# A change to a kernel

A Trainium2 kernel in Tile for eight cores. Each change is traced through the code before it is run; then its result is given, and at the end why.

## The inputs

From the reference program:

~~~python
kernel_name = 'mk_xattn_seq_d1_seqx_r2_9f31bb'
~~~

The reference program's inputs, by name, type and shape, before any split over the cores:

~~~text
x: bfloat16 [16, 512, 512]
ctx_1024: bfloat16 [16, 512, 512]
L0_xattn_wq: bfloat16 [512, 512]
L0_xattn_wk: bfloat16 [512, 512]
L0_xattn_wv: bfloat16 [512, 512]
L0_xattn_bq: bfloat16 [512]
L0_xattn_bk: bfloat16 [512]
L0_xattn_bv: bfloat16 [512]
L0_xattn_wo: bfloat16 [512, 512]
L0_xattn_bo: bfloat16 [512]
L0_xattn_ln1_g: bfloat16 [512]
L0_xattn_ln1_b: bfloat16 [512]
L0_xattn_ln2_g: bfloat16 [512]
L0_xattn_ln2_b: bfloat16 [512]
L0_xattn_w1: bfloat16 [512, 2048]
L0_xattn_b1: bfloat16 [2048]
L0_xattn_w2: bfloat16 [2048, 512]
L0_xattn_b2: bfloat16 [512]
~~~

## The kernel

This version passes the check below.

~~~python
from contextlib import ExitStack
import ml_dtypes
import numpy as np
import concourse.bass as bass
import concourse.tile as tile
from concourse import mybir
from concourse.libnrt import PhysicalAddress, get_dma_mask_from_physical
from concourse.replica_groups import logical_to_physical_core_id
BF = mybir.dt.bfloat16
F32 = mybir.dt.float32
ACT = mybir.ActivationFunctionType
ALU = mybir.AluOpType
W = "L0_xattn_"
B, S, D, H, HD, FF = 2, 512, 512, 16, 32, 2048
NEG = -1e30
EPS = 1e-5
SCALE = 1.0 / 32.0 ** 0.5
def input_shard_spec():
    s = (("core_a", "core_b", "hbm"), None, None)
    return {"x": s, "ctx_1024": s}
def _tables():
    p = np.arange(128)
    t = np.zeros((128, 4 * 128 + 512), np.float32)
    t[:, 0:128] = np.eye(128)
    for r in range(4):
        t[32 * r, 128:256] = -1.0
        t[32 * r, 256:384] = -1.0
        for i in range(26):
            d = p - 5 * i
            t[32 * r + 1 + i, 128:256] = np.where(d < 0, 0.0, 2.0 ** (25.0 * np.clip(d, 0, 5)))
            t[:, 384 + 32 * r + 1 + i] = np.where((d >= 0) & (d < 5), -(2.0 ** (-25.0 * np.clip(d, 0, 4) - 10)), 0.0)
    t[:, 512:1024] = np.where(np.arange(512)[None, :] <= p[:, None] + 384, 0.0, NEG)
    return t.astype(ml_dtypes.bfloat16)
def _send_all(tc, every, mine, store):
    n = len(mine)
    with tc.collective(replica_groups=[list(range(8))], shared_outs=[e[:] for e in every], sems=n) as cc:
        for arm in tc.SwitchCoreId([mybir.EngineType.Pool, mybir.EngineType.SP], n=128):
            rank = arm.logical % 8
            base = arm.logical - rank
            dst = logical_to_physical_core_id(base, arm.node_id_4)
            pa = PhysicalAddress.from_phys(dst, node_id=arm.node_id_4)
            if rank == 0:
                cc.wait_entry_barrier(synchronizes=[e[:] for e in every])
                cnt = 0
                for r in range(1, 8):
                    src = logical_to_physical_core_id(base + r, arm.node_id_4)
                    cnt += get_dma_mask_from_physical(src, dst).bit_count()
                for i in range(n):
                    cc.wait_inc(cc.sems[i], cnt, acquire=[every[i][:]])
                    store(i)
            else:
                mask = get_dma_mask_from_physical(int(arm) % 128, dst)
                for i in range(n):
                    cc.remote_dma(every[i][:, rank - 1, :], mine[i][:], remote_sem=cc.sems[i],
                                  pid=pa.pnc, routing_id=pa.rid, dma_engine_mask=mask)
def kernel(tc, ins, outs):
    nc = tc.nc
    out = outs[0]
    x_in, c_in = ins["x"], ins["ctx_1024"]
    w = lambda n: ins[W + n]
    P = 128
    with ExitStack() as st:
        def pool(name, bufs=1, **kw):
            return st.enter_context(tc.tile_pool(name=name, bufs=bufs, **kw))
        const = pool("const")
        wts = pool("wts")
        work = pool("work", 2)
        ps_att = pool("ps_att", 2, space=bass.MemoryType.PSUM)
        ps_mm = pool("ps_mm", 2, space=bass.MemoryType.PSUM)
        ps_pv = pool("ps_pv", 1, space=bass.MemoryType.PSUM)
        ps_tr = pool("ps_tr", 1, space=bass.MemoryType.PSUM)
        mine = [const.tile([P, D], BF, name=f"mine{i}") for i in range(8)]
        x2 = [[const.tile([P, D], F32, name=f"x2_{b}_{t}") for t in range(4)] for b in range(B)]
        early = st.enter_context(ExitStack())
        acts = early.enter_context(tc.tile_pool(name="acts", bufs=1))
        ppool = early.enter_context(tc.tile_pool(name="probs", bufs=2))
        ctx_t, x_t = [], []
        for b in range(B):
            ctx_t.append(acts.tile([P, 4, D], BF, name=f"ctx{b}"))
            x_t.append(acts.tile([P, 4, D], BF, name=f"xin{b}"))
        tok = lambda ap, b: ap[b].rearrange("(t p) d -> p t d", p=P)
        wk_t = acts.tile([P, 4, D], BF, name="wk")
        wq_t = acts.tile([P, 4, D], BF, name="wq")
        wv_t = acts.tile([P, 4, D], BF, name="wv")
        wo_t = wts.tile([P, 4, D], BF, name="wo")
        w1_t = wts.tile([P, 4, FF], BF, name="w1")
        w2_t = wts.tile([P, 16, D], BF, name="w2")
        kxn = lambda ap: ap.rearrange("(k p) n -> p k n", p=P)
        nc.sync.dma_start(out=ctx_t[0][:], in_=tok(c_in, 0))
        nc.sync.dma_start(out=x_t[0][:], in_=tok(x_in, 0))
        nc.sync.dma_start(out=wk_t[:], in_=kxn(w("wk")))
        nc.sync.dma_start(out=wq_t[:], in_=kxn(w("wq")))
        vecs = const.tile([40, P], BF, name="vecs")
        row = 0
        for n, r in (("bq", 4), ("bk", 4), ("ln1_g", 4), ("ln1_b", 4), ("ln2_g", 4), ("ln2_b", 4), ("b1", 16)):
            nc.scalar.dma_start(out=vecs[row:row + r, :], in_=w(n).rearrange("(r p) -> r p", p=P))
            row += r
        nc.sync.dma_start(out=wv_t[:], in_=kxn(w("wv")))
        bvb = const.tile([P, D], BF, name="bvb")
        bob = const.tile([P, D], BF, name="bob")
        b2b = const.tile([P, D], BF, name="b2b")
        nc.sync.dma_start(out=bvb[:], in_=w("bv")[:].partition_broadcast(P))
        nc.sync.dma_start(out=ctx_t[1][:], in_=tok(c_in, 1))
        nc.sync.dma_start(out=x_t[1][:], in_=tok(x_in, 1))
        nc.sync.dma_start(out=wo_t[:], in_=kxn(w("wo")))
        nc.sync.dma_start(out=bob[:], in_=w("bo")[:].partition_broadcast(P))
        nc.sync.dma_start(out=b2b[:], in_=w("b2")[:].partition_broadcast(P))
        nc.sync.dma_start(out=w1_t[:], in_=kxn(w("w1")))
        nc.sync.dma_start(out=w2_t[:], in_=kxn(w("w2")))
        tab = nc.inline_tensor(_tables(), name="attn_tables")
        consts = const.tile([P, 4 * P + 512], BF, name="consts")
        nc.gpsimd.dma_start(out=consts[:], in_=tab[:])
        ident, umask, negsel = (consts[:, i * P:(i + 1) * P] for i in range(3))
        vcols = consts[:, 3 * P:4 * P]
        cmask = consts[:, 4 * P:4 * P + 512]
        mhalf = const.tile([P, 4], F32, name="mhalf")
        nc.gpsimd.memset(mhalf[:], -0.5)
        mx = [const.tile([P, 4, P], BF, name=f"mx{i}") for i in range(2)]
        for t in mx:
            for q in range(4):
                nc.vector.tensor_copy(t[:, q, :], vcols)
        vps = ps_tr.tile([P, 1024], BF, name="tr")
        nc.tensor.transpose(vps[:, 0:40], vecs[:], ident[0:40, 0:40])
        vec = const.tile([P, 40], F32, name="vec")
        nc.vector.tensor_copy(vec[:], vps[:, 0:40])
        V_BQ, V_BK, V_G1, V_B1, V_G2, V_B2, V_FF = 0, 4, 8, 12, 16, 20, 24
        vcol = lambda base, i: vec[:, base + i:base + i + 1]
        vt = [acts.tile([P, 4, H, HD + 1], BF, name=f"v{b}") for b in range(B)]
        for b in range(B):
            nc.gpsimd.memset(vt[b][:, :, :, HD:HD + 1], 1.0)
        def layernorm(srcs, dsts, eng):
            mv = work.tile([P, 4, 2], F32, name="mv", bufs=3)
            for t in range(4):
                s6 = work.tile([P, 6], F32, name="s6", bufs=4)
                nc.vector.bn_stats(out=s6[:], in_=srcs[t])
                nc.vector.bn_aggr(out=mv[:, t, :], in_=s6[:])
            ve = work.tile([P, 4], F32, name="ve", bufs=3)
            nc.vector.tensor_scalar(out=ve[:], in0=mv[:, :, 1], scalar1=EPS, scalar2=None, op0=ALU.add)
            rstd = work.tile([P, 4], F32, name="rstd", bufs=3)
            nc.gpsimd.tensor_tensor(out=rstd[:], in0=ve[:], in1=mhalf[:], op=ALU.pow)
            nmr = work.tile([P, 4], F32, name="nmr", bufs=3)
            nc.vector.scalar_tensor_tensor(out=nmr[:], in0=mv[:, :, 0], scalar=-1.0, in1=rstd[:],
                                           op0=ALU.mult, op1=ALU.mult)
            for t in range(4):
                eng.tensor_scalar(out=dsts[t], in0=srcs[t], scalar1=rstd[:, t:t + 1], scalar2=nmr[:, t:t + 1],
                                  op0=ALU.mult, op1=ALU.add)
        def transpose512(srcs):
            ps = ps_tr.tile([P, 1024], BF, name="tr")
            for t in range(4):
                nc.tensor.transpose(ps[:, t * P:(t + 1) * P], srcs[t], ident)
            return ps[:, 0:512]
        def affine_evac(dst, src, scale, bias):
            nc.scalar.activation(out=dst, in_=src, func=ACT.Identity, scale=scale, bias=bias)
        def proj_inputs(b):
            ctxT = [acts.tile([P, S], BF, name="ctxT", bufs=5) for _ in range(4)]
            for c in range(4):
                ps = transpose512([ctx_t[b][:, t, c * P:(c + 1) * P] for t in range(4)])
                nc.scalar.copy(out=ctxT[c][:], in_=ps)
            xn = [acts.tile([P, D], BF, name="xn", bufs=5) for _ in range(4)]
            layernorm([x_t[b][:, t, :] for t in range(4)], [t[:] for t in xn], nc.vector if b == 0 else nc.gpsimd)
            xT = [acts.tile([P, S], BF, name="xT", bufs=5) for _ in range(4)]
            for c in range(4):
                ps = transpose512([xn[t][:, c * P:(c + 1) * P] for t in range(4)])
                affine_evac(xT[c][:], ps, vcol(V_G1, c), vcol(V_B1, c))
            for t in range(4):
                nc.gpsimd.tensor_tensor(out=x2[b][t][:], in0=x_t[b][:, t, :], in1=bob[:], op=ALU.add)
            return ctxT, xT
        def proj_qk(wt, srcT, c, bias, name):
            ps = ps_mm.tile([P, 512], F32, name="mm")
            for k in range(4):
                nc.tensor.matmul(ps[:], lhsT=wt[:, k, c * P:(c + 1) * P], rhs=srcT[k][:], start=k == 0, stop=k == 3)
            dst = acts.tile([P, S], BF, name=name, bufs=5)
            nc.scalar.activation(out=dst[:], in_=ps[:], func=ACT.Identity, bias=bias, scale=1.0)
            return dst
        def proj_v(b, ctxT):
            for t in range(4):
                ps = ps_mm.tile([P, 512], F32, name="mm")
                for k in range(4):
                    nc.tensor.matmul(ps[:], lhsT=ctxT[k][:, t * P:(t + 1) * P], rhs=wv_t[:, k, :],
                                     start=k == 0, stop=k == 3)
                nc.vector.tensor_tensor(out=vt[b][:, t, :, 0:HD], in0=ps[:].rearrange("p (h e) -> p h e", h=H),
                                        in1=bvb[:].rearrange("p (h e) -> p h e", h=H), op=ALU.add)
        KOFF = [0, 512, 896, 1152]
        def attn_max(idx, qT, kT):
            m = mx[idx % 2]
            for qt in range(4):
                n = (qt + 1) * P
                for pr in range(2):
                    ps = ps_att.tile([P, 2, 512], F32, name="att")
                    for j in range(2):
                        r = 2 * pr + j
                        nc.tensor.matmul(ps[:, j, 0:n], lhsT=qT[32 * r:32 * r + 32, qt * P:(qt + 1) * P],
                                         rhs=kT[32 * r:32 * r + 32, 0:n], start=True, stop=True)
                    for j in range(2):
                        r = 2 * pr + j
                        junk = acts.tile([P, 512], BF, name="junk", bufs=2)
                        nc.vector.tensor_tensor_reduce(
                            out=junk[:, 0:n], in0=ps[:, j, 0:n], in1=cmask[:, 384 - qt * P:384 - qt * P + n],
                            scale=1.0, scalar=-3e38, op0=ALU.add, op1=ALU.max,
                            accum_out=m[:, qt, 32 * r:32 * r + 1])
            ps = transpose512([m[:, t, :] for t in range(4)])
            mT = acts.tile([P, S], BF, name="mT", bufs=2)
            nc.scalar.copy(out=mT[:], in_=ps)
            return mT
        def attn_probs(qT, kT, mT):
            pt = [ppool.tile([P, 2, 1280], BF, name=f"pt{pr}", bufs=2) for pr in range(2)]
            for kt in range(4):
                n = S - kt * P
                for pr in range(2):
                    ps = ps_att.tile([P, 2, 512], F32, name="att")
                    for j in range(2):
                        r = 2 * pr + j
                        rows = slice(32 * r, 32 * r + 32)
                        nc.tensor.matmul(ps[:, j, 0:n], lhsT=kT[rows, kt * P:(kt + 1) * P],
                                         rhs=qT[rows, kt * P:S], start=True, stop=False)
                    for j in range(2):
                        r = 2 * pr + j
                        rows = slice(32 * r, 32 * r + 32)
                        nc.tensor.matmul(ps[:, j, 0:P], lhsT=umask[rows, :], rhs=mT[rows, kt * P:(kt + 1) * P],
                                         start=False, stop=n == P)
                        if n > P:
                            nc.tensor.matmul(ps[:, j, P:n], lhsT=negsel[rows, :], rhs=mT[rows, (kt + 1) * P:S],
                                             start=False, stop=True)
                    dst = pt[pr][:, :, KOFF[kt]:KOFF[kt] + n]
                    nc.scalar.activation(out=dst, in_=ps[:, :, 0:n], func=ACT.Exp, scale=SCALE)
            return pt
        def attn_pv(b, g, pt, oT):
            osb = [acts.tile([P, P], BF, name="osb", bufs=8) for _ in range(4)]
            for half in range(2):
                ps = ps_pv.tile([P, 2, 4, HD + 1], F32, name="pv")
                for q2 in range(2):
                    qt = 2 * half + q2
                    for r in range(4):
                        for kt in range(qt + 1):
                            o = KOFF[kt] + (qt - kt) * P
                            nc.tensor.matmul(ps[:, q2, r, :], lhsT=pt[r // 2][:, r % 2, o:o + P],
                                             rhs=vt[b][:, kt, 4 * g + r, :], start=kt == 0, stop=kt == qt)
                rec = work.tile([P, 2, 4], F32, name="rec", bufs=4)
                nc.vector.reciprocal(out=rec[:], in_=ps[:, :, :, HD])
                for q2 in range(2):
                    nc.vector.tensor_tensor(
                        out=osb[2 * half + q2][:].rearrange("p (h e) -> p h e", h=4),
                        in0=ps[:, q2, :, 0:HD], in1=rec[:, q2, :].unsqueeze(2).to_broadcast([P, 4, HD]),
                        op=ALU.mult)
            ps = transpose512([o[:] for o in osb])
            nc.scalar.copy(out=oT[g][:], in_=ps)
        def out_proj(b, oT):
            for t in range(4):
                ps = ps_mm.tile([P, 512], F32, name="mm")
                for g in range(4):
                    nc.tensor.matmul(ps[:], lhsT=oT[g][:, t * P:(t + 1) * P], rhs=wo_t[:, g, :],
                                     start=g == 0, stop=g == 3)
                nc.vector.tensor_tensor(out=x2[b][t][:], in0=ps[:], in1=x2[b][t][:], op=ALU.add)
            h = [work.tile([P, D], BF, name="h", bufs=4) for _ in range(4)]
            layernorm([t[:] for t in x2[b]], [t[:] for t in h], nc.gpsimd)
            hT = [work.tile([P, S], BF, name="hT", bufs=8) for _ in range(4)]
            for c in range(4):
                ps = transpose512([h[t][:, c * P:(c + 1) * P] for t in range(4)])
                affine_evac(hT[c][:], ps, vcol(V_G2, c), vcol(V_B2, c))
            for t in range(4):
                nc.gpsimd.tensor_tensor(out=x2[b][t][:], in0=x2[b][t][:], in1=b2b[:], op=ALU.add)
            return hT
        def ffn(b, hT, after):
            gt = []
            for f in range(16):
                ps = ps_mm.tile([P, 512], F32, name="mm")
                for c in range(4):
                    nc.tensor.matmul(ps[:], lhsT=w1_t[:, c, f * P:(f + 1) * P], rhs=hT[c][:],
                                     start=c == 0, stop=c == 3)
                gf = work.tile([P, S], BF, name="gf", bufs=18)
                nc.scalar.activation(out=gf[:], in_=ps[:], func=ACT.Gelu, bias=vcol(V_FF, f), scale=1.0)
                gt.append(gf)
            for t in range(4):
                ps = ps_mm.tile([P, 512], F32, name="mm")
                for f in range(16):
                    nc.tensor.matmul(ps[:], lhsT=gt[f][:, t * P:(t + 1) * P], rhs=w2_t[:, f, :],
                                     start=f == 0, stop=f == 15)
                nc.vector.tensor_tensor(out=mine[b * 4 + t][:], in0=ps[:], in1=x2[b][t][:], op=ALU.add)
        hTs = []
        for b in range(B):
            ctxT, xT = proj_inputs(b)
            oT = [work.tile([P, S], BF, name="oT", bufs=8) for _ in range(4)]
            kq = []
            for g in range(4):
                kT = proj_qk(wk_t, ctxT, g, vcol(V_BK, g), "kT")
                qT = proj_qk(wq_t, xT, g, vcol(V_BQ, g), "qT")
                mT = attn_max(4 * b + g, qT, kT)
                if g == 0:
                    proj_v(b, ctxT)
                pt = attn_probs(qT, kT, mT)
                attn_pv(b, g, pt, oT)
            hTs.append(out_proj(b, oT))
        early.close()
        land = pool("land", reuse_waits="tile")
        every = [land.tile([P, 7, D], BF, name=f"every{i}") for i in range(8)]
        for b in range(B):
            ffn(b, hTs[b], None)
        ov = out.rearrange("(r b) (t p) d -> b t p r d", b=B, p=P)
        def store(i):
            o = ov[i // 4, i % 4]
            nc.sync.dma_start(out=o[:, 0:1, :], in_=mine[i][:].unsqueeze(1))
            nc.sync.dma_start(out=o[:, 1:8, :], in_=every[i][:])
        _send_all(tc, every, mine, store)
~~~

## The check

Each version is built for the chip and then run in the instruction-level simulator with its race detector on. The run must end, and the outputs must be finite and agree with the reference within bounds. A version can fail by a data race, a semaphore race, a deadlock, NaN or inf, wrong values, a read of memory that it has not written, or a refusal by the build. The simulator fills memory that was never written with NaN and refuses most reads of bytes that still belong to an earlier tile. Tile gives a tile its slot at its first write; tiles of one tag take their slots in the order in which the code first writes them, while other ready work may be reordered; a deadlock over slots is found when the kernel is built. The race detector takes semaphore waits and drains, with what follows from them, as order. Queue order serves between TensorE's matmuls and transposes, except in the row-tile case below; on another engine it does not order a compute instruction's write after an earlier compute instruction's read, whatever the distance. It also counts as data races, when nothing orders them, two engines on one PSUM bank and 32-partition quadrant, reads included; two matmuls from different row tiles of one tiling mode into one bank and quadrant; and two Pool instructions in which different Q7 cores both read or both write the same 16 partitions, the cores being counted from each operand's start partition. A wait on an engine's compute instruction covers its earlier compute instructions. Most reads of SBUF or PSUM bytes last written under another tensor's name are refused, padding included.

## Change 1, to the kernel above

~~~diff
--- before.py
+++ after.py
@@ -1,3 +1,4 @@
+from collections import deque
 from contextlib import ExitStack
 import ml_dtypes
 import numpy as np
@@ -15,21 +16,27 @@
 NEG = -1e30
 EPS = 1e-5
 SCALE = 1.0 / 32.0 ** 0.5
+SHIFT = 416.0
+SUM_LO, SUM_HI = 1e-33, 1e36
 def input_shard_spec():
     s = (("core_a", "core_b", "hbm"), None, None)
     return {"x": s, "ctx_1024": s}
 def _tables():
     p = np.arange(128)
-    t = np.zeros((128, 4 * 128 + 512), np.float32)
+    t = np.zeros((128, 5 * 128 + 512), np.float32)
     t[:, 0:128] = np.eye(128)
     for r in range(4):
-        t[32 * r, 128:256] = -1.0
-        t[32 * r, 256:384] = -1.0
+        for c in (128, 256):
+            t[32 * r, c:c + 128] = -1.0
+            t[32 * r + 27, c:c + 128] = SHIFT
+        t[:, 384 + 32 * r + 27] = 1.0
         for i in range(26):
             d = p - 5 * i
             t[32 * r + 1 + i, 128:256] = np.where(d < 0, 0.0, 2.0 ** (25.0 * np.clip(d, 0, 5)))
-            t[:, 384 + 32 * r + 1 + i] = np.where((d >= 0) & (d < 5), -(2.0 ** (-25.0 * np.clip(d, 0, 4) - 10)), 0.0)
-    t[:, 512:1024] = np.where(np.arange(512)[None, :] <= p[:, None] + 384, 0.0, NEG)
+            v = np.where((d >= 0) & (d < 5), -(2.0 ** (-25.0 * np.clip(d, 0, 4) - 10)), 0.0)
+            t[:, 384 + 32 * r + 1 + i] = v
+            t[32 * r + 1 + i, 512:640] = v
+    t[:, 640:1152] = np.where(np.arange(512)[None, :] <= p[:, None] + 384, 0.0, NEG)
     return t.astype(ml_dtypes.bfloat16)
 def _send_all(tc, every, mine, store):
     n = len(mine)
@@ -59,47 +66,47 @@
     x_in, c_in = ins["x"], ins["ctx_1024"]
     w = lambda n: ins[W + n]
     P = 128
+    PE, ACTE, DVE = mybir.EngineType.PE, mybir.EngineType.Activation, mybir.EngineType.DVE
     with ExitStack() as st:
         def pool(name, bufs=1, **kw):
             return st.enter_context(tc.tile_pool(name=name, bufs=bufs, **kw))
         const = pool("const")
-        wts = pool("wts")
         work = pool("work", 2)
-        ps_att = pool("ps_att", 2, space=bass.MemoryType.PSUM)
+        ps_att = pool("ps_att", 1, space=bass.MemoryType.PSUM)
         ps_mm = pool("ps_mm", 2, space=bass.MemoryType.PSUM)
         ps_pv = pool("ps_pv", 1, space=bass.MemoryType.PSUM)
         ps_tr = pool("ps_tr", 1, space=bass.MemoryType.PSUM)
         mine = [const.tile([P, D], BF, name=f"mine{i}") for i in range(8)]
         x2 = [[const.tile([P, D], F32, name=f"x2_{b}_{t}") for t in range(4)] for b in range(B)]
-        early = st.enter_context(ExitStack())
-        acts = early.enter_context(tc.tile_pool(name="acts", bufs=1))
-        ppool = early.enter_context(tc.tile_pool(name="probs", bufs=2))
-        ctx_t, x_t = [], []
-        for b in range(B):
-            ctx_t.append(acts.tile([P, 4, D], BF, name=f"ctx{b}"))
-            x_t.append(acts.tile([P, 4, D], BF, name=f"xin{b}"))
+        wo_t = const.tile([P, 4, D], BF, name="wo")
+        w1_t = const.tile([P, 4, FF], BF, name="w1")
+        w2_t = const.tile([P, 16, D], BF, name="w2")
+        attn_st = st.enter_context(ExitStack())
+        ap_ = attn_st.enter_context(tc.tile_pool(name="attn", bufs=1))
+        raw_st = attn_st.enter_context(ExitStack())
+        raw = raw_st.enter_context(tc.tile_pool(name="raw", bufs=1, side="right"))
         tok = lambda ap, b: ap[b].rearrange("(t p) d -> p t d", p=P)
-        wk_t = acts.tile([P, 4, D], BF, name="wk")
-        wq_t = acts.tile([P, 4, D], BF, name="wq")
-        wv_t = acts.tile([P, 4, D], BF, name="wv")
-        wo_t = wts.tile([P, 4, D], BF, name="wo")
-        w1_t = wts.tile([P, 4, FF], BF, name="w1")
-        w2_t = wts.tile([P, 16, D], BF, name="w2")
         kxn = lambda ap: ap.rearrange("(k p) n -> p k n", p=P)
-        nc.sync.dma_start(out=ctx_t[0][:], in_=tok(c_in, 0))
-        nc.sync.dma_start(out=x_t[0][:], in_=tok(x_in, 0))
-        nc.sync.dma_start(out=wk_t[:], in_=kxn(w("wk")))
-        nc.sync.dma_start(out=wq_t[:], in_=kxn(w("wq")))
+        ctx_t = [raw.tile([P, 4, D], BF, name=f"ctx{b}") for b in range(B)]
+        x_t = [raw.tile([P, 4, D], BF, name=f"xin{b}") for b in range(B)]
+        wk_t, wq_t, wv_t = (raw.tile([P, 4, D], BF, name=n) for n in ("wk", "wq", "wv"))
+        consts = const.tile([P, 5 * P + 512], BF, name="consts")
         vecs = const.tile([40, P], BF, name="vecs")
-        row = 0
-        for n, r in (("bq", 4), ("bk", 4), ("ln1_g", 4), ("ln1_b", 4), ("ln2_g", 4), ("ln2_b", 4), ("b1", 16)):
-            nc.scalar.dma_start(out=vecs[row:row + r, :], in_=w(n).rearrange("(r p) -> r p", p=P))
-            row += r
-        nc.sync.dma_start(out=wv_t[:], in_=kxn(w("wv")))
-        bvb = const.tile([P, D], BF, name="bvb")
         bob = const.tile([P, D], BF, name="bob")
         b2b = const.tile([P, D], BF, name="b2b")
-        nc.sync.dma_start(out=bvb[:], in_=w("bv")[:].partition_broadcast(P))
+        tab = nc.inline_tensor(_tables(), name="attn_tables")
+        nc.scalar.dma_start(out=consts[:, 0:P], in_=tab[:, 0:P])
+        for h in range(2):
+            nc.sync.dma_start(out=x_t[0][:, 2 * h:2 * h + 2, :], in_=tok(x_in, 0)[:, 2 * h:2 * h + 2, :])
+            nc.scalar.dma_start(out=ctx_t[0][:, 2 * h:2 * h + 2, :], in_=tok(c_in, 0)[:, 2 * h:2 * h + 2, :])
+        nc.sync.dma_start(out=wk_t[:], in_=kxn(w("wk")))
+        row = 0
+        for n, r in (("bq", 4), ("bv", 4), ("ln1_g", 4), ("ln1_b", 4), ("ln2_g", 4), ("ln2_b", 4), ("b1", 16)):
+            nc.gpsimd.dma_start(out=vecs[row:row + r, :], in_=w(n).rearrange("(r p) -> r p", p=P))
+            row += r
+        nc.sync.dma_start(out=wq_t[:], in_=kxn(w("wq")))
+        nc.sync.dma_start(out=consts[:, P:], in_=tab[:, P:])
+        nc.sync.dma_start(out=wv_t[:], in_=kxn(w("wv")))
         nc.sync.dma_start(out=ctx_t[1][:], in_=tok(c_in, 1))
         nc.sync.dma_start(out=x_t[1][:], in_=tok(x_in, 1))
         nc.sync.dma_start(out=wo_t[:], in_=kxn(w("wo")))
@@ -107,194 +114,346 @@
         nc.sync.dma_start(out=b2b[:], in_=w("b2")[:].partition_broadcast(P))
         nc.sync.dma_start(out=w1_t[:], in_=kxn(w("w1")))
         nc.sync.dma_start(out=w2_t[:], in_=kxn(w("w2")))
-        tab = nc.inline_tensor(_tables(), name="attn_tables")
-        consts = const.tile([P, 4 * P + 512], BF, name="consts")
-        nc.gpsimd.dma_start(out=consts[:], in_=tab[:])
-        ident, umask, negsel = (consts[:, i * P:(i + 1) * P] for i in range(3))
-        vcols = consts[:, 3 * P:4 * P]
-        cmask = consts[:, 4 * P:4 * P + 512]
+        ident, umask, negsel, vcols, vT = (consts[:, i * P:(i + 1) * P] for i in range(5))
+        cmask = consts[:, 5 * P:5 * P + 512]
         mhalf = const.tile([P, 4], F32, name="mhalf")
         nc.gpsimd.memset(mhalf[:], -0.5)
-        mx = [const.tile([P, 4, P], BF, name=f"mx{i}") for i in range(2)]
-        for t in mx:
-            for q in range(4):
-                nc.vector.tensor_copy(t[:, q, :], vcols)
-        vps = ps_tr.tile([P, 1024], BF, name="tr")
-        nc.tensor.transpose(vps[:, 0:40], vecs[:], ident[0:40, 0:40])
-        vec = const.tile([P, 40], F32, name="vec")
-        nc.vector.tensor_copy(vec[:], vps[:, 0:40])
-        V_BQ, V_BK, V_G1, V_B1, V_G2, V_B2, V_FF = 0, 4, 8, 12, 16, 20, 24
-        vcol = lambda base, i: vec[:, base + i:base + i + 1]
-        vt = [acts.tile([P, 4, H, HD + 1], BF, name=f"v{b}") for b in range(B)]
+        negc = const.tile([P, 1], F32, name="negc")
+        nc.gpsimd.memset(negc[:], -SHIFT * SCALE)
+        ones = const.tile([P, 1], BF, name="ones")
+        nc.gpsimd.memset(ones[:], 1.0)
+        vt = [ap_.tile([P, 4, H, HD + 1], BF, name=f"v{b}") for b in range(B)]
         for b in range(B):
             nc.gpsimd.memset(vt[b][:, :, :, HD:HD + 1], 1.0)
-        def layernorm(srcs, dsts, eng):
-            mv = work.tile([P, 4, 2], F32, name="mv", bufs=3)
-            for t in range(4):
-                s6 = work.tile([P, 6], F32, name="s6", bufs=4)
-                nc.vector.bn_stats(out=s6[:], in_=srcs[t])
-                nc.vector.bn_aggr(out=mv[:, t, :], in_=s6[:])
-            ve = work.tile([P, 4], F32, name="ve", bufs=3)
-            nc.vector.tensor_scalar(out=ve[:], in0=mv[:, :, 1], scalar1=EPS, scalar2=None, op0=ALU.add)
-            rstd = work.tile([P, 4], F32, name="rstd", bufs=3)
-            nc.gpsimd.tensor_tensor(out=rstd[:], in0=ve[:], in1=mhalf[:], op=ALU.pow)
-            nmr = work.tile([P, 4], F32, name="nmr", bufs=3)
-            nc.vector.scalar_tensor_tensor(out=nmr[:], in0=mv[:, :, 0], scalar=-1.0, in1=rstd[:],
-                                           op0=ALU.mult, op1=ALU.mult)
-            for t in range(4):
-                eng.tensor_scalar(out=dsts[t], in0=srcs[t], scalar1=rstd[:, t:t + 1], scalar2=nmr[:, t:t + 1],
-                                  op0=ALU.mult, op1=ALU.add)
-        def transpose512(srcs):
-            ps = ps_tr.tile([P, 1024], BF, name="tr")
-            for t in range(4):
-                nc.tensor.transpose(ps[:, t * P:(t + 1) * P], srcs[t], ident)
-            return ps[:, 0:512]
-        def affine_evac(dst, src, scale, bias):
-            nc.scalar.activation(out=dst, in_=src, func=ACT.Identity, scale=scale, bias=bias)
-        def proj_inputs(b):
-            ctxT = [acts.tile([P, S], BF, name="ctxT", bufs=5) for _ in range(4)]
-            for c in range(4):
-                ps = transpose512([ctx_t[b][:, t, c * P:(c + 1) * P] for t in range(4)])
-                nc.scalar.copy(out=ctxT[c][:], in_=ps)
-            xn = [acts.tile([P, D], BF, name="xn", bufs=5) for _ in range(4)]
-            layernorm([x_t[b][:, t, :] for t in range(4)], [t[:] for t in xn], nc.vector if b == 0 else nc.gpsimd)
-            xT = [acts.tile([P, S], BF, name="xT", bufs=5) for _ in range(4)]
-            for c in range(4):
-                ps = transpose512([xn[t][:, c * P:(c + 1) * P] for t in range(4)])
-                affine_evac(xT[c][:], ps, vcol(V_G1, c), vcol(V_B1, c))
+        mx = [const.tile([P, P], BF, name=f"mx{i}") for i in range(2)]
+        mxs = ap_.tile([P, 4, P], BF, name="mxs")
+        vec = const.tile([P, 40], F32, name="vec")
+        V_BQ, V_BV, V_G1, V_B1, V_G2, V_B2, V_FF = 0, 4, 8, 12, 16, 20, 24
+        vcol = lambda base, i: vec[:, base + i:base + i + 1]
+        recs = [const.tile([P, 8, 8], F32, name=f"recs{b}") for b in range(B)]
+        kT = [[ap_.tile([P, S], BF, name=f"kT{b}{g}") for g in range(4)] for b in range(B)]
+        qT = [[ap_.tile([P, S], BF, name=f"qT{b}{g}") for g in range(4)] for b in range(B)]
+        oT = [[const.tile([P, S], BF, name=f"oT{b}{g}") for g in range(4)] for b in range(B)]
+        def ln_tile(src, dst, key, eng):
+            s6 = work.tile([P, 6], F32, name="s6", bufs=4)
+            mv = work.tile([P, 2], F32, name="mv", bufs=4)
+            nc.vector.bn_stats(out=s6[:], in_=src)
+            nc.vector.bn_aggr(out=mv[:], in_=s6[:])
+            rstd = work.tile([P, 1], F32, name="rstd", bufs=4)
+            nc.vector.tensor_scalar(out=rstd[:], in0=mv[:, 1:2], scalar1=EPS, scalar2=None, op0=ALU.add)
+            nc.gpsimd.tensor_tensor(out=rstd[:], in0=rstd[:], in1=mhalf[:, 0:1], op=ALU.pow)
+            eng.tensor_scalar(out=dst, in0=src, scalar1=mv[:, 0:1], scalar2=rstd[:], op0=ALU.subtract, op1=ALU.mult)
+        def transpose4(srcs, ps_pool, tag):
+            ps = ps_pool.tile([P, 1024], BF, name=tag)
+            for t, s in enumerate(srcs):
+                nc.tensor.transpose(ps[:, t * P:(t + 1) * P], s, ident)
+            return ps[:, 0:len(srcs) * P]
+        def affine(eng, dst, src, scale, bias):
+            if eng is nc.scalar:
+                nc.scalar.activation(out=dst, in_=src, func=ACT.Identity, scale=scale, bias=bias)
+            else:
+                eng.tensor_scalar(out=dst, in0=src, scalar1=scale, scalar2=bias, op0=ALU.mult, op1=ALU.add)
+        def copy(eng, dst, src):
+            if eng is nc.scalar:
+                nc.scalar.copy(out=dst, in_=src)
+            else:
+                eng.tensor_copy(out=dst, in_=src)
+        ctxT = [[raw.tile([P, S], BF, name=f"ctxT{c}", bufs=2) for c in range(4)] for b in range(B)]
+        xT = [[raw.tile([P, S], BF, name=f"xT{c}", bufs=2) for c in range(4)] for b in range(B)]
+        xn = [[raw.tile([P, D], BF, name=f"xn{t}", bufs=1) for t in range(4)] for b in range(B)]
+        spare = [(ps_tr, "tr"), (ps_mm, "mm"), (ps_pv, "pv"), (ps_mm, "mm")]
+        def tr_ctx(b, c, where, eng):
+            ps = transpose4([ctx_t[b][:, t, c * P:(c + 1) * P] for t in range(4)], *where)
+            copy(eng, ctxT[b][c][:], ps)
+        def ln_x(b, eng):
+            for t in range(4):
+                ln_tile(x_t[b][:, t, :], xn[b][t][:], "x", eng)
             for t in range(4):
                 nc.gpsimd.tensor_tensor(out=x2[b][t][:], in0=x_t[b][:, t, :], in1=bob[:], op=ALU.add)
-            return ctxT, xT
-        def proj_qk(wt, srcT, c, bias, name):
+        def tr_x(b, c, where, eng):
+            ps = transpose4([xn[b][t][:, c * P:(c + 1) * P] for t in range(4)], *where)
+            affine(eng, xT[b][c][:], ps, vcol(V_G1, c), vcol(V_B1, c))
+        def gemm(lhs, rhs, n=4):
             ps = ps_mm.tile([P, 512], F32, name="mm")
-            for k in range(4):
-                nc.tensor.matmul(ps[:], lhsT=wt[:, k, c * P:(c + 1) * P], rhs=srcT[k][:], start=k == 0, stop=k == 3)
-            dst = acts.tile([P, S], BF, name=name, bufs=5)
-            nc.scalar.activation(out=dst[:], in_=ps[:], func=ACT.Identity, bias=bias, scale=1.0)
-            return dst
-        def proj_v(b, ctxT):
-            for t in range(4):
-                ps = ps_mm.tile([P, 512], F32, name="mm")
-                for k in range(4):
-                    nc.tensor.matmul(ps[:], lhsT=ctxT[k][:, t * P:(t + 1) * P], rhs=wv_t[:, k, :],
-                                     start=k == 0, stop=k == 3)
-                nc.vector.tensor_tensor(out=vt[b][:, t, :, 0:HD], in0=ps[:].rearrange("p (h e) -> p h e", h=H),
-                                        in1=bvb[:].rearrange("p (h e) -> p h e", h=H), op=ALU.add)
-        KOFF = [0, 512, 896, 1152]
-        def attn_max(idx, qT, kT):
-            m = mx[idx % 2]
+            for k in range(n):
+                nc.tensor.matmul(ps[:], lhsT=lhs(k), rhs=rhs(k), start=k == 0, stop=k == n - 1)
+            return ps
+        def proj_k(b, g):
+            ps = gemm(lambda k: wk_t[:, k, g * P:(g + 1) * P], lambda k: ctxT[b][k][:])
+            jk = work.tile([P, P], BF, name="jk")
+            km = work.tile([P, 1], F32, name="km")
+            nc.vector.tensor_scalar(out=jk[:], in0=ps[:, 0:P], scalar1=-1.0 / P, scalar2=0.0, op0=ALU.mult, op1=ALU.add,
+                                    accum_out=km[:])
+            nc.vector.tensor_scalar(out=kT[b][g][:], in0=ps[:], scalar1=km[:], scalar2=None, op0=ALU.add)
+        def proj_q(b, g):
+            ps = gemm(lambda k: wq_t[:, k, g * P:(g + 1) * P], lambda k: xT[b][k][:])
+            nc.scalar.activation(out=qT[b][g][:], in_=ps[:], func=ACT.Identity, bias=vcol(V_BQ, g), scale=1.0)
+        def proj_v(b, t):
+            ps = gemm(lambda k: ctxT[b][k][:, t * P:(t + 1) * P], lambda k: wv_t[:, k, :])
+            nc.vector.tensor_copy(out=vt[b][:, t, :, 0:HD], in_=ps[:].rearrange("p (h e) -> p h e", h=H))
+        rows = [slice(32 * r, 32 * r + 32) for r in range(4)]
+        N_OF = [512, 384, 256, 128]
+        def scores(ps, off, b, g, kt):
+            for r in range(4):
+                nc.tensor.matmul(ps[:, r, off:off + N_OF[kt]], lhsT=kT[b][g][rows[r], kt * P:(kt + 1) * P],
+                                 rhs=qT[b][g][rows[r], kt * P:S], start=True, stop=False)
+        def first_scores(ps, off, b, g):
+            for r in range(4):
+                nc.tensor.matmul(ps[:, r, off:off + P], lhsT=qT[b][g][rows[r], 0:P], rhs=kT[b][g][rows[r], 0:P],
+                                 start=True, stop=True)
+            for r in range(4):
+                jm = work.tile([P, P], BF, name="jm")
+                nc.vector.tensor_tensor_reduce(out=jm[:], in0=ps[:, r, off:off + P], in1=cmask[:, 384:512], scale=1.0,
+                                               scalar=-3e38, op0=ALU.add, op1=ALU.max,
+                                               accum_out=mx[g % 2][:, 32 * r:32 * r + 1])
+        def wall(ps, off, rhs, stop=True):
+            for r in range(4):
+                nc.tensor.matmul(ps[:, r, off:off + P], lhsT=umask[rows[r], :], rhs=rhs[rows[r], :],
+                                 start=False, stop=stop)
+        def expo(ps, n, name):
+            pt = ap_.tile([P, 4, n], BF, name=name, bufs=2)
+            nc.scalar.activation(out=pt[:], in_=ps[:, :, 0:n], func=ACT.Exp, scale=SCALE, bias=negc[:])
+            return pt
+        quads = [(b, g) for b in range(B) for g in range(4)]
+        pts = [[None] * 3 for _ in quads]
+        mTs = [None] * 8
+        osb = [None] * 8
+        def max_T(G):
+            ps = transpose4([mx[G % 2][:]], ps_tr, "tr")
+            mTs[G] = work.tile([P, P], BF, name="mT")
+            nc.vector.tensor_copy(out=mTs[G][:], in_=ps)
+        def sec_first(G):
+            ps = ps_att.tile([P, 4, 512], F32, name="att")
+            first_scores(ps, 0, *quads[G])
+        def sec_a(G):
+            ps = ps_att.tile([P, 4, 512], F32, name="att")
+            scores(ps, 0, *quads[G], 0)
+            wall(ps, 0, mTs[G])
+            pts[G][0] = expo(ps, 512, "ptA")
+        def sec_b(G):
+            ps = ps_att.tile([P, 4, 512], F32, name="att")
+            scores(ps, 0, *quads[G], 1)
+            wall(ps, 0, vT)
+            if G + 1 < 8:
+                first_scores(ps, 384, *quads[G + 1])
+            pts[G][1] = expo(ps, 384, "ptB")
+        def sec_c(G):
+            ps = ps_att.tile([P, 4, 512], F32, name="att")
+            scores(ps, 0, *quads[G], 2)
+            wall(ps, 0, vT)
+            scores(ps, 256, *quads[G], 3)
+            wall(ps, 256, vT)
+            pts[G][2] = expo(ps, 384, "ptC")
+        def pt_block(p, r, qt, kt):
+            if kt < 2:
+                return p[kt][:, r, (qt - kt) * P:(qt - kt + 1) * P]
+            return p[2][:, r, (qt - 2) * P:(qt - 1) * P] if kt == 2 else p[2][:, r, 256:384]
+        def pv(b, g, p, ob, half, rec):
+            ps = ps_pv.tile([P, 2, 4, HD + 1], F32, name="pv")
+            for q2 in range(2):
+                qt = 2 * half + q2
+                for r in range(4):
+                    for kt in range(qt + 1):
+                        nc.tensor.matmul(ps[:, q2, r, :], lhsT=pt_block(p, r, qt, kt), rhs=vt[b][:, kt, 4 * g + r, :],
+                                         start=kt == 0, stop=kt == qt)
+            pv_ = ps[:].rearrange("p a b e -> p (a b) e")
+            nc.vector.reciprocal(out=rec, in_=pv_[:, :, HD])
+            nc.vector.tensor_tensor(out=ob[:, 2 * half:2 * half + 2, :].rearrange("p a (h e) -> p (a h) e", h=4),
+                                    in0=pv_[:, :, 0:HD], in1=rec.unsqueeze(2).to_broadcast([P, 8, HD]), op=ALU.mult)
+        def do_pv(G, half):
+            b, g = quads[G]
+            if half == 0:
+                osb[G] = ap_.tile([P, 4, P], BF, name="osb", bufs=2)
+            pv(b, g, pts[G], osb[G], half, recs[b][:, 2 * g + half, :])
+        def out_T(b, g, ob):
+            ps = transpose4([ob[:, t, :] for t in range(4)], ps_tr, "tr")
+            nc.vector.tensor_scalar(out=oT[b][g][:], in0=ps, scalar1=vcol(V_BV, g), scalar2=None, op0=ALU.add)
+        def do_out_T(G):
+            out_T(*quads[G], osb[G])
+        def exact_quad(b, g):
             for qt in range(4):
                 n = (qt + 1) * P
-                for pr in range(2):
-                    ps = ps_att.tile([P, 2, 512], F32, name="att")
-                    for j in range(2):
-                        r = 2 * pr + j
-                        nc.tensor.matmul(ps[:, j, 0:n], lhsT=qT[32 * r:32 * r + 32, qt * P:(qt + 1) * P],
-                                         rhs=kT[32 * r:32 * r + 32, 0:n], start=True, stop=True)
-                    for j in range(2):
-                        r = 2 * pr + j
-                        junk = acts.tile([P, 512], BF, name="junk", bufs=2)
-                        nc.vector.tensor_tensor_reduce(
-                            out=junk[:, 0:n], in0=ps[:, j, 0:n], in1=cmask[:, 384 - qt * P:384 - qt * P + n],
-                            scale=1.0, scalar=-3e38, op0=ALU.add, op1=ALU.max,
-                            accum_out=m[:, qt, 32 * r:32 * r + 1])
-            ps = transpose512([m[:, t, :] for t in range(4)])
-            mT = acts.tile([P, S], BF, name="mT", bufs=2)
-            nc.scalar.copy(out=mT[:], in_=ps)
-            return mT
-        def attn_probs(qT, kT, mT):
-            pt = [ppool.tile([P, 2, 1280], BF, name=f"pt{pr}", bufs=2) for pr in range(2)]
-            for kt in range(4):
-                n = S - kt * P
-                for pr in range(2):
-                    ps = ps_att.tile([P, 2, 512], F32, name="att")
-                    for j in range(2):
-                        r = 2 * pr + j
-                        rows = slice(32 * r, 32 * r + 32)
-                        nc.tensor.matmul(ps[:, j, 0:n], lhsT=kT[rows, kt * P:(kt + 1) * P],
-                                         rhs=qT[rows, kt * P:S], start=True, stop=False)
-                    for j in range(2):
-                        r = 2 * pr + j
-                        rows = slice(32 * r, 32 * r + 32)
-                        nc.tensor.matmul(ps[:, j, 0:P], lhsT=umask[rows, :], rhs=mT[rows, kt * P:(kt + 1) * P],
-                                         start=False, stop=n == P)
-                        if n > P:
-                            nc.tensor.matmul(ps[:, j, P:n], lhsT=negsel[rows, :], rhs=mT[rows, (kt + 1) * P:S],
-                                             start=False, stop=True)
-                    dst = pt[pr][:, :, KOFF[kt]:KOFF[kt] + n]
-                    nc.scalar.activation(out=dst, in_=ps[:, :, 0:n], func=ACT.Exp, scale=SCALE)
-            return pt
-        def attn_pv(b, g, pt, oT):
-            osb = [acts.tile([P, P], BF, name="osb", bufs=8) for _ in range(4)]
+                ps = ps_att.tile([P, 4, 512], F32, name="att")
+                for r in range(4):
+                    nc.tensor.matmul(ps[:, r, 0:n], lhsT=qT[b][g][rows[r], qt * P:(qt + 1) * P],
+                                     rhs=kT[b][g][rows[r], 0:n], start=True, stop=True)
+                for r in range(4):
+                    jl = work.tile([P, 512], BF, name="jl", bufs=1)
+                    nc.vector.tensor_tensor_reduce(
+                        out=jl[:, 0:n], in0=ps[:, r, 0:n], in1=cmask[:, 384 - qt * P:384 - qt * P + n],
+                        scale=1.0, scalar=-3e38, op0=ALU.add, op1=ALU.max, accum_out=mxs[:, qt, 32 * r:32 * r + 1])
+            mT = work.tile([P, S], BF, name="mTs", bufs=1)
+            nc.vector.tensor_copy(out=mT[:], in_=transpose4([mxs[:, t, :] for t in range(4)], ps_tr, "tr"))
+            p = []
+            for kts in ((0,), (1,), (2, 3)):
+                ps = ps_att.tile([P, 4, 512], F32, name="att")
+                off = 0
+                for kt in kts:
+                    scores(ps, off, b, g, kt)
+                    wall(ps, off, mT[:, kt * P:(kt + 1) * P], stop=kt == 3)
+                    if kt < 3:
+                        for r in range(4):
+                            nc.tensor.matmul(ps[:, r, off + P:off + N_OF[kt]], lhsT=negsel[rows[r], :],
+                                             rhs=mT[rows[r], (kt + 1) * P:S], start=False, stop=True)
+                    off += N_OF[kt]
+                p.append(expo(ps, off, "pt" + "ABC"[kts[0]]))
+            ob = ap_.tile([P, 4, P], BF, name="osb", bufs=2)
             for half in range(2):
-                ps = ps_pv.tile([P, 2, 4, HD + 1], F32, name="pv")
-                for q2 in range(2):
-                    qt = 2 * half + q2
-                    for r in range(4):
-                        for kt in range(qt + 1):
-                            o = KOFF[kt] + (qt - kt) * P
-                            nc.tensor.matmul(ps[:, q2, r, :], lhsT=pt[r // 2][:, r % 2, o:o + P],
-                                             rhs=vt[b][:, kt, 4 * g + r, :], start=kt == 0, stop=kt == qt)
-                rec = work.tile([P, 2, 4], F32, name="rec", bufs=4)
-                nc.vector.reciprocal(out=rec[:], in_=ps[:, :, :, HD])
-                for q2 in range(2):
-                    nc.vector.tensor_tensor(
-                        out=osb[2 * half + q2][:].rearrange("p (h e) -> p h e", h=4),
-                        in0=ps[:, q2, :, 0:HD], in1=rec[:, q2, :].unsqueeze(2).to_broadcast([P, 4, HD]),
-                        op=ALU.mult)
-            ps = transpose512([o[:] for o in osb])
-            nc.scalar.copy(out=oT[g][:], in_=ps)
-        def out_proj(b, oT):
-            for t in range(4):
-                ps = ps_mm.tile([P, 512], F32, name="mm")
+                rec = work.tile([P, 8], F32, name="rec")
+                pv(b, g, p, ob, half, rec[:])
+            out_T(b, g, ob)
+        def flag(b):
+            r = recs[b][:].rearrange("p a b -> p (a b)")
+            t1 = work.tile([P, 64], F32, name="t1", bufs=1)
+            t2 = work.tile([P, 64], F32, name="t2", bufs=1)
+            bad = work.tile([P, 1], BF, name="bad", bufs=1)
+            nc.vector.tensor_scalar(out=t1[:], in0=r, scalar1=1.0 / SUM_HI, scalar2=None, op0=ALU.is_lt)
+            nc.vector.scalar_tensor_tensor(out=t2[:], in0=r, scalar=1.0 / SUM_LO, in1=t1[:], op0=ALU.is_gt, op1=ALU.add,
+                                           accum_out=bad[:])
+            ps = ps_tr.tile([P, 512], F32, name="tr")
+            nc.tensor.matmul(ps[0:1, 0:1], lhsT=bad[:], rhs=ones[:], start=True, stop=True)
+            fl = work.tile([1, 1], mybir.dt.int32, name="fl")
+            nc.vector.tensor_copy(fl[:], ps[0:1, 0:1])
+            return fl
+        def fallback(b, fl):
+            v = nc.values_load(fl[0:1, 0:1], engines=[PE, ACTE, DVE], min_val=0, max_val=128 * 64)
+            with tc.If(v != 0, preferred_fallthrough_block=False, name=f"exact{b}"):
                 for g in range(4):
-                    nc.tensor.matmul(ps[:], lhsT=oT[g][:, t * P:(t + 1) * P], rhs=wo_t[:, g, :],
-                                     start=g == 0, stop=g == 3)
-                nc.vector.tensor_tensor(out=x2[b][t][:], in0=ps[:], in1=x2[b][t][:], op=ALU.add)
-            h = [work.tile([P, D], BF, name="h", bufs=4) for _ in range(4)]
-            layernorm([t[:] for t in x2[b]], [t[:] for t in h], nc.gpsimd)
-            hT = [work.tile([P, S], BF, name="hT", bufs=8) for _ in range(4)]
-            for c in range(4):
-                ps = transpose512([h[t][:, c * P:(c + 1) * P] for t in range(4)])
-                affine_evac(hT[c][:], ps, vcol(V_G2, c), vcol(V_B2, c))
-            for t in range(4):
-                nc.gpsimd.tensor_tensor(out=x2[b][t][:], in0=x2[b][t][:], in1=b2b[:], op=ALU.add)
-            return hT
-        def ffn(b, hT, after):
-            gt = []
+                    exact_quad(b, g)
+        hT = [[const.tile([P, S], BF, name=f"hT{c}", bufs=1) for c in range(4)] for b in range(B)]
+        hn = [None, None]
+        def out_proj(b, t):
+            if t == 0:
+                hn[b] = [work.tile([P, D], BF, name="h", bufs=4) for _ in range(4)]
+            ps = gemm(lambda g: oT[b][g][:, t * P:(t + 1) * P], lambda g: wo_t[:, g, :])
+            nc.vector.tensor_tensor(out=x2[b][t][:], in0=ps[:], in1=x2[b][t][:], op=ALU.add)
+            ln_tile(x2[b][t][:], hn[b][t][:], "h", nc.vector if t % 2 else nc.gpsimd)
+            nc.gpsimd.tensor_tensor(out=x2[b][t][:], in0=x2[b][t][:], in1=b2b[:], op=ALU.add)
+        def tr_h(b, c, where, eng):
+            ps = transpose4([hn[b][t][:, c * P:(c + 1) * P] for t in range(4)], *where)
+            affine(eng, hT[b][c][:], ps, vcol(V_G2, c), vcol(V_B2, c))
+        gts = [[None] * 16 for _ in range(B)]
+        def ffn1(b, f):
+            ps = gemm(lambda c: w1_t[:, c, f * P:(f + 1) * P], lambda c: hT[b][c][:])
+            gf = late.tile([P, S], BF, name="gf", bufs=20)
+            nc.scalar.activation(out=gf[:], in_=ps[:], func=ACT.Gelu, bias=vcol(V_FF, f), scale=1.0)
+            gts[b][f] = gf
+        acc = {}
+        def ffn2(b, t, part):
+            if part == 0:
+                acc[b, t] = ps_mm.tile([P, 512], F32, name="mm")
+            ps = acc[b, t]
+            for f in range(4 * part, 4 * part + 4):
+                nc.tensor.matmul(ps[:], lhsT=gts[b][f][:, t * P:(t + 1) * P], rhs=w2_t[:, f, :],
+                                 start=f == 0, stop=f == 15)
+            if part == 3:
+                nc.vector.tensor_tensor(out=mine[b * 4 + t][:], in0=ps[:], in1=x2[b][t][:], op=ALU.add)
+        fill = deque()
+        done = set()
+        def put(key, fn, *a):
+            fill.append((key, fn, a))
+        def pump(n):
+            for _ in range(min(n, len(fill))):
+                key, fn, a = fill.popleft()
+                fn(*a)
+                done.add(key)
+        def ensure(key):
+            while key not in done:
+                pump(1)
+        with tc.manual_schedule(engines={PE}):
+            ln_x(0, nc.vector)
+            for c in range(4):
+                tr_ctx(0, c, spare[c], nc.scalar)
+            vps = ps_tr.tile([P, 1024], BF, name="tr")
+            nc.tensor.transpose(vps[:, 0:40], vecs[:], ident[0:40, 0:40])
+            nc.scalar.copy(out=vec[:], in_=vps[:, 0:40])
+            for t in mx:
+                nc.vector.tensor_copy(t[:], vcols)
+            for q in range(4):
+                nc.gpsimd.tensor_copy(mxs[:, q, :], vcols)
+            proj_k(0, 0)
+            for c in range(4):
+                tr_x(0, c, spare[c], nc.scalar)
+            proj_q(0, 0)
+            proj_k(0, 1)
+            sec_first(0)
+            proj_q(0, 1)
+            max_T(0)
+            proj_v(0, 0)
+            for t in range(1, 4):
+                put(f"v0{t}", proj_v, 0, t)
+            for g in (2, 3):
+                put(f"k0{g}", proj_k, 0, g)
+                put(f"q0{g}", proj_q, 0, g)
+            ln_x(1, nc.gpsimd)
+            for c in range(4):
+                put(f"c{c}", tr_ctx, 1, c, spare[0], nc.vector)
+            for c in range(4):
+                put(f"x{c}", tr_x, 1, c, spare[0], nc.scalar)
+            for g in range(4):
+                put(f"k1{g}", proj_k, 1, g)
+                put(f"q1{g}", proj_q, 1, g)
+            for t in range(4):
+                put(f"v1{t}", proj_v, 1, t)
+            def quad(G, n):
+                b, g = quads[G]
+                sec_a(G)
+                if G:
+                    do_pv(G - 1, 1)
+                pump(n)
+                if G < 7:
+                    ensure("q%d%d" % quads[G + 1]) if G else None
+                sec_b(G)
+                if G:
+                    do_out_T(G - 1)
+                pump(n)
+                sec_c(G)
+                if G < 7:
+                    max_T(G + 1)
+                if g == 0:
+                    ensure(f"v{b}3")
+                do_pv(G, 0)
+                pump(n)
+            for G in range(4):
+                quad(G, 1)
+            ensure("q10")
+            quad(4, 1)
+            fl = flag(0)
+            pump(3)
+            fallback(0, fl)
+            for t in range(4):
+                out_proj(0, t)
+            pump(100)
+            raw_st.close()
+            late = st.enter_context(tc.tile_pool(name="late", bufs=1, side="right", reuse_waits="tile"))
+            for c in range(4):
+                tr_h(0, c, spare[c % 2], nc.scalar)
             for f in range(16):
-                ps = ps_mm.tile([P, 512], F32, name="mm")
-                for c in range(4):
-                    nc.tensor.matmul(ps[:], lhsT=w1_t[:, c, f * P:(f + 1) * P], rhs=hT[c][:],
-                                     start=c == 0, stop=c == 3)
-                gf = work.tile([P, S], BF, name="gf", bufs=18)
-                nc.scalar.activation(out=gf[:], in_=ps[:], func=ACT.Gelu, bias=vcol(V_FF, f), scale=1.0)
-                gt.append(gf)
-            for t in range(4):
-                ps = ps_mm.tile([P, 512], F32, name="mm")
-                for f in range(16):
-                    nc.tensor.matmul(ps[:], lhsT=gt[f][:, t * P:(t + 1) * P], rhs=w2_t[:, f, :],
-                                     start=f == 0, stop=f == 15)
-                nc.vector.tensor_tensor(out=mine[b * 4 + t][:], in0=ps[:], in1=x2[b][t][:], op=ALU.add)
-        hTs = []
-        for b in range(B):
-            ctxT, xT = proj_inputs(b)
-            oT = [work.tile([P, S], BF, name="oT", bufs=8) for _ in range(4)]
-            kq = []
-            for g in range(4):
-                kT = proj_qk(wk_t, ctxT, g, vcol(V_BK, g), "kT")
-                qT = proj_qk(wq_t, xT, g, vcol(V_BQ, g), "qT")
-                mT = attn_max(4 * b + g, qT, kT)
-                if g == 0:
-                    proj_v(b, ctxT)
-                pt = attn_probs(qT, kT, mT)
-                attn_pv(b, g, pt, oT)
-            hTs.append(out_proj(b, oT))
-        early.close()
-        land = pool("land", reuse_waits="tile")
-        every = [land.tile([P, 7, D], BF, name=f"every{i}") for i in range(8)]
-        for b in range(B):
-            ffn(b, hTs[b], None)
+                ffn1(0, f)
+            for t in range(4):
+                for p in range(4):
+                    put(f"f2{t}{p}", ffn2, 0, t, p)
+            for G in range(5, 8):
+                quad(G, 1)
+            do_pv(7, 1)
+            pump(1)
+            do_out_T(7)
+            fl = flag(1)
+            pump(3)
+            fallback(1, fl)
+            for t in range(4):
+                out_proj(1, t)
+            pump(100)
+            attn_st.close()
+            land = st.enter_context(tc.tile_pool(name="land", bufs=1, reuse_waits="tile"))
+            every = [land.tile([P, 7, D], BF, name=f"every{i}") for i in range(8)]
+            for c in range(4):
+                tr_h(1, c, spare[c % 2], nc.scalar)
+            for f in range(16):
+                ffn1(1, f)
+            for t in range(4):
+                for p in range(4):
+                    ffn2(1, t, p)
         ov = out.rearrange("(r b) (t p) d -> b t p r d", b=B, p=P)
         def store(i):
             o = ov[i // 4, i % 4]
~~~

### Trace

1. Hunks in diff order.
- `_tables`: 1152 columns. Row 32r+27 holds 416 in umask/negsel, column 32r+27 of vcols holds 1.0, and a new block `vT` is added.
- Pools: `ps_att` goes to one slot. The weights move to `const`. `attn` opens on the left and `raw` on the right.
- Loads: x, ctx and consts are split; vecs loads move to Pool; bv replaces bk.
- Helpers: `ln_tile`, `transpose4` into tags tr/mm/pv, `proj_k` with mean removal, `expo` with a bias.
- Attention: `sec_a/b/c`, `pv`, `recs`, `flag`, `fallback` under `tc.If`.
- Order: PE under `manual_schedule`, with a `fill` queue. `late` and `land` are reopened over freed space.

2. PSUM banks. `att` is [P,4,512] F32 = 8192 B = 4 banks, one slot. mm takes 2, pv 1, tr 1, which makes 8. `transpose4` tiles of [P,1024] BF are 2048 B, so they fit one bank under mm, pv or tr; the true pv tile is 2·4·33·4 = 1056 B.

3. Do two row tiles meet in one bank? `ps[:, r, off:...]` gives head r bank r, and its operands are `rows[r]`. scores, wall, negsel and first_scores all keep r to bank r. Every other bank gets operands starting at partition 0 (128 rows, or 40 in vecs). No meeting.

4. Flags. sec_b: scores start over columns 0:384, wall adds to 0:128, then first_scores starts at 384:512 and clears bank r's bits. The Trainium skill's PSUM page says such a clear harms only a group that still has additions to come; the wall is already issued, and in the same row tile. sec_c starts kt=3 at 256 after kt=2's wall. In exact_quad, negsel for kt=2 precedes the start of kt=3. Columns 128:384 carry no stop flag, and on the chip `last_mm` does nothing.

5. Bank conflict: in sec_b the DVE reduces 384:512 and ScalarE exponentiates 0:384 of the same banks. Both use the one tile `ps`, and same-bank pairs of two engines within a tensor are serialized by the framework. Closed.

6. Values. Block A's diagonal: s − max + 416 via `mTs[G]` row 27, then bias −416·0.17678 = −73.54, giving exp(scale·(s−max)). Other blocks use `vT`, whose rows 32r and 32r+27 are zero, so exp(scale·s − 73.54). Only queries 0..127 see the max form, and they attend only block 0, so no row mixes the two. For scores near 0 the sum is about 130·1e-32 ≈ 1.5e-30, above SUM_LO = 1e-33; bf16 and fp32 both hold it. Causal mask: a key one past the query gets −2^15, times scale about −5800. Sums outside 1e-33..1e36 raise the flag and are recomputed.

7. Dropped bk adds a constant per query, as does the mean over the first 128 keys. bv is added after normalising, at partition = feature g·128+p, by `scalar1=vcol(V_BV, g)`. Both cancel correctly.

8. Indexing. `pt_block`: kt=1, qt=3 reads columns 256:384 of ptB. kt=2, qt=3 reads 128:256. kt=3 reads 256:384. mx parity: g = G mod 4, so `mx[g % 2]` and `mx[G % 2]` agree. recs rows 2g+half fill 0..7, and `flag(0)` follows quad(4), which ran do_pv(3,1) and do_out_T(3).

9. Fill queue. G=0 needs k01/q01, issued directly. G=1 ensures q02 and G=3 ensures q10, reached after c0..c3, x0..x3 and k10. G=4 ensures q11 and later v13, the last item. No ensure runs on an empty queue.

10. Slots with PE fixed in code order. ptA(G) is released by do_pv(G,1) in quad G+1, before sec_a(G+2). At fallback(0), pts[4] and osb[4] are live; one slot of each tag is left, and exact_quad uses one per tag at a time. xn has one buffer, and xn[1] is written by ln_x(1) after tr_x(0). hT[1] is written after ffn1(0). gf has 20 slots against 16 live.

11. Could `acc` block mm? In quads 5-7, 9 ffn2 parts go, then 1, then 3: 13, so part 0 of t=3 is issued and holds one slot while out_proj(1,0..3) needs mm. Slots come from a free pool, so the other slot serves all four projections in turn; `pump(100)` then finishes acc. With strict rotation out_proj(1,1) would block, but the allocator described takes whatever slot is free.

12. Fallback. `engines=[PE, ACTE, DVE]`: exact_quad uses tensor, vector and scalar only. `mxs` is filled by gpsimd from vcols beforehand. fl is written by the DVE from `ps[0:1, 0:1]`, which the matmul wrote.

13. Is `bad` legal? It is BF16 and receives an `accum_out` of an add over 64 zeros and ones. Counts up to 64 are exact in bf16, so values are right. Whether the builder's low-precision check covers this output is not in the printed lines. The old max `accum_out` into bf16 is a different reduction, so the point stays open as a risk.

14. Space per partition: const about 79 KiB, attn about 48, raw about 48, work about 9, so about 184 of 208 KiB. Later: 79 + 9 + late 20 + land 56 = 164. Pools close in stack order on each side: raw is alone on the right, attn is last on the left.

15. Reads before writes. expo reads 0:512, 0:384 and 0:384, all written. pv writes all 8×33 columns. raw's last readers precede `raw_st.close()`. land covers attn bytes with `reuse_waits="tile"`, and rank 0's entry barrier names `every`.

16. Pool's compute operands all start at partition 0 and none is in PSUM; `eng` for PSUM sources is vector or scalar. VectorE takes one PSUM input each time.

17. Forecast: no printed line leads to a certain fault. The riskiest new access is ScalarE's exponent beside the DVE maxima in sec_b's banks, closed by same-bank serialization within the one tile `ps`. The residual risks are a refusal of the bf16 `accum_out=bad[:]` and the held mm slot in step 11. A pass is the likelier result.

Verdict before the run: it passes the check (chance of passing: 66 in 100).

### Result

The version deadlocked.

~~~text
concourse.bass_interp.DeadlockException: Deadlock detected!
Tile ptA_1214 (needed by I-1141, BassTileConditionalBlock from kernel.py::320) is waiting for a slot of tag 'ptA' (without tag= or offset=, a tile's tag is its name) of pool 'attn' (bufs=2); only 1 of that tag's slots is held (by ptA_965), but this control-flow block can't start until as many are free as its body uses.
If the tiles on a line above must be live at the same time, raise bufs= for their tag or give some of them another tag.
Core 0, ins I-1815, InstMatmult from kernel.py::179 deadlocked waiting for instruction I-1308, InstTensorScalarPtr from kernel.py::270 to complete in instruction I-1815
Core 0, ins I-1815, InstMatmult from kernel.py::179 deadlocked waiting for instruction I-1141, BassTileConditionalBlock from kernel.py::320 to start in instruction I-1815
Core 0, ins I-1816, InstMatmult from kernel.py::179 deadlocked waiting for instruction I-1475, InstTensorScalarPtr from kernel.py::270 to complete in instruction I-1816
Core 0, ins I-1816, InstMatmult from kernel.py::179 deadlocked waiting for instruction I-1815, InstMatmult from kernel.py::179 to start in instruction I-1816
Core 0, ins I-1817, InstMatmult from kernel.py::179 deadlocked waiting for instruction I-1816, InstMatmult from kernel.py::179 to start in instruction I-1817
Core 0, ins I-1819, InstTensorTensor from kernel.py::329 deadlocked waiting for instruction I-1818, InstMatmult from kernel.py::179 to complete in instruction I-1819
Core 0, ins I-1822, InstBNStats from kernel.py::140 deadlocked 
~~~

## Trying a fix

The message says that ptA_1214, inside the conditional block I-1141, waits on tag 'ptA' (bufs=2) with only one slot held, by ptA_965. A block starts only when all the slots its body uses are free; that must be two. The held tile is likely `pts[4][0]`: `quad(4, 1)` runs before `fallback(0, fl)`, but `do_pv(4, 1)` reads it in `quad(5, 1)`, after the block in fixed PE order. Hence neither can proceed, and the `out_proj` matmuls behind `oT` wait too. The sharing in `exact_quad` set this off. `ptB`, `ptC` and `osb` have the same shape. The repair must free the block from the live quad: one-slot tags of its own do so without moving quad 4's second half ahead of the branch.

~~~diff
--- before.py
+++ after.py
@@ -211,6 +211,6 @@
                 nc.tensor.matmul(ps[:, r, off:off + P], lhsT=umask[rows[r], :], rhs=rhs[rows[r], :],
                                  start=False, stop=stop)
-        def expo(ps, n, name):
-            pt = ap_.tile([P, 4, n], BF, name=name, bufs=2)
+        def expo(ps, n, name, bufs=2):
+            pt = ap_.tile([P, 4, n], BF, name=name, bufs=bufs)
             nc.scalar.activation(out=pt[:], in_=ps[:, :, 0:n], func=ACT.Exp, scale=SCALE, bias=negc[:])
             return pt
@@ -297,6 +297,6 @@
                                              rhs=mT[rows[r], (kt + 1) * P:S], start=False, stop=True)
                     off += N_OF[kt]
-                p.append(expo(ps, off, "pt" + "ABC"[kts[0]]))
-            ob = ap_.tile([P, 4, P], BF, name="osb", bufs=2)
+                p.append(expo(ps, off, "xpt" + "ABC"[kts[0]], 1))
+            ob = ap_.tile([P, 4, P], BF, name="xosb", bufs=1)
             for half in range(2):
                 rec = work.tile([P, 8], F32, name="rec")
~~~

No tile outside the blocks holds a slot of the new tags. Within a block each quad's PV matmuls and transposes precede the next quad's work on PE, so one slot per tag serves all four. The tags add 4096 + 3072 + 3072 + 1024 = 11264 bytes, about 193 KiB of 208 in total. The remaining risk is a race or a second deadlock hidden by this one, such as the held mm slot; a pass is somewhat likelier. Chance of passing: 64 in 100.

The patched version passed the check.

The pass confirms that tags of their own let the blocks start. The four renamed tags were tested only together, so no run shows which of them was needed. The patch cures the cycle and leaves the order of the fast path alone. It gives up 11264 bytes per partition while `attn` is open. No other place needs mending. The patched version was not run on a chip.

## Why change 1 failed

The deciding rule is in the message: a control-flow block "can't start until as many are free as its body uses". A slot that the body would free and reuse quad by quad counts at its start all the same.

Before the change no tile of the attention was allocated inside a control-flow block, so a tile waited for a slot of its tag alone, and PE was not under `tc.manual_schedule`.

The build stops while the instructions are being ordered, so nothing reaches a chip.

The trace in hindsight. Step 10 went wrong. It had the facts: "At fallback(0), pts[4] and osb[4] are live; one slot of each tag is left". It then closed on "exact_quad uses one per tag at a time", which assumed that the conditional body could begin with one free slot and recycle it. A Tile `If` is scheduled as a discrete unit, and its demand on a tag must be free before it starts.

Step 17 was wrong in turn that "no printed line leads to a certain fault" and in its forecast of a pass: it omitted this place and ranked other risks. Step 13's bf16 `accum_out=bad[:]` and step 11's held mm slot remain unchanged in the patched version, which passes, so neither is a fault under the check. `fallback(1, fl)` would not meet this one: `do_pv(7, 1)` and `do_out_T(7)` precede it.

To carry over. When a Tile conditional body allocates tiles under a tag also used outside, count the slots the whole body uses and require that many free at its start. A tile whose last reader comes after the block in a manually ordered queue counts as held.
